# A change to a kernel

A Trainium2 kernel in raw Bass. Each change is traced through the code before it is run; then its result is given, and at the end why.

## The inputs

The reference program's inputs, by name, type and shape:

~~~text
x: float32 [6250, 128]
src: int32 [206250]
dst: int32 [206250]
edge_weight: float32 [206250]
L0_gnn_W: float32 [128, 128]
L0_gnn_W_gate: float32 [128, 1]
L0_gnn_b_gate: float32 [1]
L1_gnn_W: float32 [128, 128]
L1_gnn_b: float32 [128]
L2_gnn_W_msg: float32 [256, 128]
L2_gnn_b_msg: float32 [128]
L2_gnn_W_upd: float32 [256, 128]
L2_gnn_b_upd: float32 [128]
L3_gnn_hyperedge_weight: float32 [6250]
L3_gnn_W: float32 [128, 128]
L3_gnn_b: float32 [128]
L3_gnn_gamma: float32 [128]
L3_gnn_beta: float32 [128]
~~~

## The kernel

This version passes the check below. Parts that the changes do not touch are left out, as marked.

~~~python
from contextlib import ExitStack
import concourse.bass as bass
import numpy as np
from concourse import mybir
from concourse.bass import IndirectOffsetOnAxis
F32, I32, BF16, F16 = mybir.dt.float32, mybir.dt.int32, mybir.dt.bfloat16, mybir.dt.float16
ALU = mybir.AluOpType
ACT = mybir.ActivationFunctionType
AX = mybir.AxisListType
P = 128
NODES, EDGES = 6250, 206250
TILES = -(-NODES // P)
LAST = NODES - (TILES - 1) * P
WD = 2
WCOLS = WD * TILES
GROUPS = 25
WINDOWS = GROUPS * P
HOT = 8
# ... lines 19 to 25 stand in the diff
ROWS = P * SAMPLES
PADDED = ROWS * ALIGN + P
NO_NODE = 16384
FITS = P // ALIGN - 1
LOW = 2048.0
WIDE = P + 2
# ... lines 32 to 40 stand in the diff
        return t[:, j]
    return t[:, bass.ds(j, 1)].rearrange("p a f -> p (a f)")
def slab(t, j):
    if isinstance(j, int):
        return t[j]
    return t[bass.ds(j, 1)].rearrange("a p n -> (a p) n")
def on(j, lag=0):
# ... lines 48 to 57 stand in the diff
        body(j, 0, j)
    with eng.Fori(0, (TILES - peel) // SLOTS) as k:
        for u in range(SLOTS):
# ... lines 61 to 74 stand in the diff
    def __call__(self, ins):
        self.n += 1
        ins.then_inc(self.sem, 1)
        self.eng.wait_ge(self.sem, self.start + self.n)
def gnn_kernel(nc, x, src, dst, edge_weight, w0, wg0, bg0, w1, b1, wm, bm, wu, bu, hyper, w3, b3, gamma, beta, out):
    ctx = ExitStack()
    with ctx:
        sems = {}
        def s(name):
            if name not in sems:
                sems[name] = ctx.enter_context(nc.semaphore(name))
            return sems[name]
        place = [16512]
        def at(name, shape, dt, offset):
            size = int(np.prod(shape[1:])) * ESIZE[dt]
            return nc.alloc_sbuf_tensor_at(name, shape, dt, offset=offset), offset + -(-size // 32) * 32
        def keep(name, shape, dt):
            t, place[0] = at(name, shape, dt, place[0])
            return t
        src_pad = nc.dram_tensor("src_pad", (PADDED,), I32).ap()
# ... lines 95 to 105 stand in the diff
        w_h = keep("w_h", [P, 2, P], F32)
        w_s = keep("w_s", [P, P], F32)
        b1s = keep("b1s", [P, P], F32)
        bus = keep("bus", [P, P], F32)
        bmu = keep("bmu", [P, P], F32)
        cols = keep("cols", [P, 8], F32)
# ... lines 112 to 117 left out
        binv = keep("binv", [P, TILES], F32)
        hyp = keep("hyp", [P, TILES], F32)
        t49 = keep("t49", [P, 3, TILES], F32)
        small = keep("small", [P, SLOTS, 8], F32)
# ... lines 122 to 151 stand in the diff
        diff, o = at("diff", [P, P], I32, o)
# ... lines 153 to 159 stand in the diff
        hs0, o = at("hs0", [P, SLOTS, P], F32, o)
        hts0, o = at("hts0", [P, SLOTS, P], F32, o)
        assert o <= nc.sbuf_usable_end, o
# ... lines 163 to 169 stand in the diff
        hrow, o = at("hrow", [P, SLOTS, P], F32, o)
        upd, o = at("upd", [P, SLOTS, 2, P], F32, o)
        hbig, o2 = at("hbig", [P, 2, SET, P], F32, o)
        dbig, _ = at("dbig", [P, 2, SET, P], F32, o2)
# ... lines 174 to 182 left out
        shift, g = at("shift", [P, TILES], F32, g)
        one_hot, g = at("one_hot", [P, P], F32, g)
        dinv, g = at("dinv", [P, TILES], F32, g)
# ... lines 186 to 192 stand in the diff
            return bass.AP(ap.tensor, 0, [[0, P], [1, n]])
# ... lines 194 to 207 stand in the diff
                sp.dma_start(b[0:EDGES].rearrange("(a b) -> a b", a=15), a.rearrange("(a b) -> a b", a=15)).then_inc(s("pad_in"), 16)
            sp.wait_ge(s("pads"), 2)
            for k, b in ((1, dst_pad), (0, src_pad), (0, w_pad)):
                sp.dma_start(vec(b[EDGES:PADDED]), pad_rows[0:1, k, :]).then_inc(s("pad_in"), 16)
            sp.dma_start(X[:, 0:TILES - 1, :], x[0:(TILES - 1) * P].rearrange("(i p) f -> p i f", p=P)).then_inc(s("x_in"), 16)
            sp.wait_ge(s("x_zero"), 1)
            sp.dma_start(X[0:LAST, TILES - 1, :], x[(TILES - 1) * P:NODES]).then_inc(s("x_in"), 16)
            for to, of in ((w0g[:, 0:P], w0), (w0g[:, P:P + 1], wg0), (w3s[:], w3), (w_h[:, 0], wu[0:P]),
# ... lines 216 to 218 left out
                           (cols[:, 2:3], gamma.rearrange("(a b) -> a b", b=1)), (cols[:, 3:4], beta.rearrange("(a b) -> a b", b=1))):
                sp.dma_start(to, of).then_inc(s("weights_in"), 16)
            sp.wait_ge(s("x_zero"), 2)
            sp.dma_start(hrows[0:TILES - 1, :], hyper[0:(TILES - 1) * P].rearrange("(i p) -> i p", p=P)).then_inc(s("weights_in"), 16)
# ... lines 223 to 228 stand in the diff
                if general:
# ... lines 230 to 257 stand in the diff
                sp.dma_start(h_dram.rearrange("(i p) f -> p i f", p=P), rows_all[:]).then_inc(s("g_table"), 16)
                with sp.Fori(0, CHUNKS) as c:
                    sp.wait_ge(s("g_free"), c + (ph * (CHUNKS + 1) + 1))
                    for a, b in enumerate((src_pad, dst_pad, w_pad)):
                        sp.dma_start(edge_in[:, a:a + 1], b[bass.ds(c * P, P)].rearrange("(a b) -> a b", b=1)).then_inc(s("g_in"), 16)
# ... lines 263 to 272 stand in the diff
            g.memset(pad_rows[0:1, 0, :], 0).then_inc(s("pads"), 1)
            g.memset(pad_rows[0:1, 1, :], NO_NODE).then_inc(s("pads"), 1)
            g.memset(X[:, TILES - 1, :], 0.0).then_inc(s("x_zero"), 1)
            g.memset(hrows[:], 0.0).then_inc(s("x_zero"), 1)
            g.iota(diff[:], pattern=[[1, P]], base=0, channel_multiplier=-1).then_inc(s("iotas"), 1)
# ... lines 278 to 289 stand in the diff
                pool.wait_ge(s("meta"), GROUPS // 5)
                g.iota(gio[:], pattern=[[1, P]], base=0, channel_multiplier=0, allow_small_or_imprecise_dtypes=True)
                g.iota(shift[:], pattern=[[-P, TILES]], base=0, channel_multiplier=0, allow_small_or_imprecise_dtypes=True).then_inc(s("g_iotas"), 1)
# ... lines 293 to 301 left out
        def _(pe):
            mm, tr = nc.tensor.matmul, nc.tensor.transpose
# ... lines 304 to 308 left out
            tr(ps[:, 0, 2 * P:3 * P], wraw[:, 2], ident[:]).then_inc(s("w_ps"), 1)
# ... lines 310 to 312 left out
            mm(ps[:, 1, 2 * P:3 * P], wraw[:, 6], wraw[:, 3], start=True, stop=True).then_inc(s("w_ps"), 1)
            pe.wait_ge(s("hot_samples"), 1)
            for f in range(SAMPLES):
                last = mm(ps[:, 2, 0:GROUPS], hot_b[:, f, :], hot_g[:, f, :], start=f == 0, stop=f == SAMPLES - 1)
            last.then_inc(s("hist_ps"), 1)
            pe.wait_ge(s("hist"), 1)
# ... lines 319 to 325 stand in the diff
                    if later(j, 2):
                        pe.wait_ge(s("h0_copied"), j - 1)
                    tr(ps[:, 4 + c % 2, 0:P], hs0[:, c % SLOTS], ident[:]).then_inc(s("h0_turned"), 1)
                if on(j, 1):
                    t, d = j - 1, c - 1
                    pe.wait_ge(s("h0_copied"), t + 1)
                    if later(t, 2):
                        pe.wait_ge(s("h0_done"), t - 1)
                    mm(ps[:, 6 + d % 2, 0:P + 1], hts0[:, d % SLOTS], w0g[:], start=True, stop=True).then_inc(s("h0_mm"), 1)
            tiles_loop(pe, first_step, 1)
            with pe.Fori(0, GROUPS // 5) as k:
                for u in range(5):
                    n = k * 5 + u
                    pe.wait_ge(s("pre"), n + 1)
                    for a in range(3):
                        last = tr(ps[:, u, a * P:(a + 1) * P], pre[:, u, a], ident[:])
                    last.then_inc(s("turned"), 1)
            def general_sum(ph):
                with pe.Fori(0, CHUNKS) as c:
                    with pe.Fori(0, TILES) as j:
# ... lines 346 to 411 stand in the diff
                            pe.wait_ge(s(f"agg_ready{ph}"), t + 1)
                            if later(t, 2):
                                pe.wait_ge(s(f"aggt_ready{ph}"), t - 1)
# ... lines 415 to 417 left out
                            tr(ps[:, 4 + d % 2, 0:P], agg[:, d % SLOTS], ident[:]).then_inc(s(f"t_done{ph}"), 1)
                        if ph != 3 and on(j, 2):
# ... lines 420 to 424 left out
                            if ph == 1:
                                last = mm(o[:, 0:P], aggt[:, d % SLOTS, 0], w1t[:], start=True, stop=True)
                            elif ph == 2:
                                mm(o[:, 0:P], aggt[:, d % SLOTS, 0], w_s[:], start=True, stop=True)
                                last = mm(o[:, 0:2 * P], aggt[:, d % SLOTS, 1], w_h[:].rearrange("p a f -> p (a f)"), start=False, stop=True, skip_group_check=True)
                            else:
                                last = mm(o[:, 0:P], w3s[:], aggt[:, d % SLOTS, 0], start=True, stop=True)
                            last.then_inc(s(f"mm_done{ph}"), 1)
                    if general:
                        general_sum(ph)
                    else:
                        pe.wait_ge(s(f"h_ready{ph}"), SET if ph < 4 else TILES)
# ... lines 437 to 439 left out
            def last_step(j, k, c):
                if on(j):
# ... lines 442 to 444 left out
                    tr(ps[:, 4 + c % 2, 0:P], hrow[:, c % SLOTS], ident[:]).then_inc(s("y_turned"), 1)
            tiles_loop(pe, last_step, 0)
        @block.vector
        def _(dve):
# ... lines 449 to 455 stand in the diff
            dve.wait_ge(s("consts"), 1)
            dve.wait_ge(s("weights_in"), 16 * 17)
            v.tensor_scalar(wraw[:, 6], ones[:], cols[:, 0:1], None, ALU.mult)
# ... lines 459 to 466 left out
            ch = Chain(dve, s("dve"))
# ... lines 468 to 471 left out
            ch(v.tensor_scalar(smp[:, 1], runs, 8, None, ALU.logical_shift_right))
            ch(v.tensor_copy(smpf[:], smp[:]))
            v.tensor_tensor(hot_g[:], io_b[:, 0:GROUPS].unsqueeze(1).to_broadcast([P, SAMPLES, GROUPS]),
                            smpf[:, 1].unsqueeze(2).to_broadcast([P, SAMPLES, GROUPS]), ALU.is_equal)
# ... lines 476 to 493 stand in the diff
                c = Chain(dve, s(f"norm{ph}"))
                half = lambda a: stats[:, :, a]
                v.tensor_tensor(t49[:, 0], half(1), half(4), ALU.add)
                v.tensor_tensor(t49[:, 1], half(1), half(4), ALU.subtract)
# ... lines 498 to 500 left out
                v.scalar_tensor_tensor(t49[:, 1], t49[:, 1], 0.25, t49[:, 2], ALU.mult, ALU.add).then_inc(s(f"var{ph}"), 1)
                dve.wait_ge(s(f"std{ph}"), 1)
                c(v.reciprocal(rstd[:], t49[:, 1]))
                v.scalar_tensor_tensor(nmr[:], t49[:, 0], -0.5, rstd[:], ALU.mult, ALU.mult).then_inc(s(f"normed{ph}"), 1)
            dve.wait_ge(s("x_in"), 32)
            for j in range(TILES):
                last = v.bn_stats(stats[:, j], X[:, j])
            last.then_inc(s("stats0"), 1)
# ... lines 509 to 518 left out
            dve.wait_ge(s("h0_done"), TILES)
            with dve.Fori(0, GROUPS // 5) as k:
                for u in range(5):
# ... lines 522 to 527 left out
                    v.tensor_copy(pre[:, u, 2], field(2).bitcast(F32))
                    c(v.scalar_tensor_tensor(pre[:, u, 1], field(1), float(TILES), ri[:, u, 1], ALU.mult, ALU.add))
                    c(v.tensor_scalar(pre[:, u, 1], pre[:, u, 1], basef[:, bass.ds(n, 1)], -1.0, ALU.add, ALU.max))
# ... lines 531 to 548 stand in the diff
                c(v.tensor_copy(indeg[:], extra[:, :, 0]))
                v.tensor_scalar(t49[:, 0], indeg[:], 1.0, None, ALU.max)
                c(v.tensor_scalar(t49[:, 1], indeg[:], 0.0, None, ALU.is_gt))
                c(v.reciprocal(t49[:, 2], t49[:, 0]))
                c(v.tensor_tensor(binv[:], t49[:, 2], t49[:, 1], ALU.mult))
            def general_sum(ph):
                to, of = (0, 1) if ph in (0, 4) else (1, 0)
                v.memset(acc[:], 0.0).then_inc(s("g_free"), 1)
                dve.wait_ge(s("g_free"), ph * (CHUNKS + 1) + 1)
                with dve.Fori(0, CHUNKS) as n:
                    c = Chain(dve, s("g_chain"), (n + ph * CHUNKS) * 2)
                    dve.wait_ge(s("g_in"), (n + (ph * CHUNKS + 1)) * 48)
# ... lines 561 to 565 left out
                    v.tensor_scalar(pick[:], edge_in[:, of:of + 1], float(NODES - 1), None, ALU.min).then_inc(s("g_pick"), 1)
# ... lines 567 to 569 left out
                    with dve.Fori(0, TILES) as j:
                        v.tensor_scalar(one_hot[:], gio[:], keys[:, bass.ds(j + 2, 1)], keys[:, 1:2], ALU.is_equal, ALU.mult).then_inc(s("g_hot"), 1)
                        dve.wait_ge(s("g_mm"), (n + ph * CHUNKS) * TILES + j + 1)
                        v.tensor_tensor(row(acc, j), row(acc, j), ps[:, 0, 0:WIDE], ALU.add).then_inc(s("g_add"), 1)
                        dve.wait_ge(s("g_add"), (n + ph * CHUNKS) * TILES + j + 1)
            def layers(general):
                def hots(j, h):
                    b = h % 2
                    hot = j * TILE_HOTS + h
                    if not (isinstance(j, int) and j == 0 and h < 2):
# ... lines 580 to 586 stand in the diff
                                    meta_w[:, pairs].unsqueeze(3).to_broadcast([P, PAIRS, WEIGHTS, WCOLS, 2]), ALU.mult).then_inc(s("hot_ready"), 1)
                def add_four(t, b, g):
                    n, e = t * FOURS + g, (b + g) % 2
                    lo, hi = 4 * g, min(4 * g + 4, TILES)
                    dve.wait_ge(s("four_done"), n + 1)
# ... lines 592 to 602 stand in the diff
                if general:
                    dve.wait_ge(s("g_iotas"), 1)
                    v.memset(rows_all[:], 0.0).then_inc(s("g_zero"), 1)
                    dve.wait_ge(s("g_zero"), 1)
                    v.tensor_copy(rows_all[:, :, 0:P], H0[:]).then_inc(s("g_rows_all"), 1)
                    general_sum(0)
# ... lines 609 to 620 stand in the diff
                def split(ph):
                    if ph == 1:
                        counts_stored(dve)
                    for c in range(SET):
                        dve.wait_ge(s(f"split_h{ph}"), c + 1)
                        to = Ha[:, c * SET:(c + 1) * SET, 0:P]
                        v.tensor_copy(to, hbig[:, c % 2]).then_inc(s(f"split_hi{ph}"), 1)
# ... lines 628 to 630 left out
                        v.tensor_tensor(dbig[:, c % 2], hbig[:, c % 2], to, ALU.subtract).then_inc(s(f"split_d{ph}"), 1)
                for ph in (1, 2, 3, 4):
# ... lines 633 to 663 left out
                    def step(j, k, c, ph=ph):
# ... lines 665 to 674 left out
                        if on(j) and not general:
# ... lines 676 to 681 left out
                            elif ph == 3:
# ... lines 683 to 687 left out
                                hi = Hb[:, j, 0:P] if isinstance(j, int) else Hb[:, bass.ds(j, 1), 0:P].rearrange("p a f -> p (a f)")
# ... lines 689 to 730 left out
            flat = OT[:].rearrange("p i n -> p (i n)")
            lots = [(a, min(a + 512, NODES)) for a in range(0, NODES, 512)]
            for n, (a, z) in enumerate(lots):
                last = v.bn_stats(stats[:, n], flat[:, a:z])
# ... lines 735 to 749 left out
        def _(act):
# ... lines 751 to 759 left out
            def first_step(j, k, c):
# ... lines 761 to 764 left out
                if on(j, 2):
# ... lines 766 to 768 left out
                    a.activation(small[:, d % SLOTS, 0:1], o[:, P:P + 1], ACT.Sigmoid, bias=cols[:, 4:5]).then_inc(s("gated"), 1)
                    act.wait_ge(s("gated"), t + 1)
# ... lines 771 to 801 stand in the diff
                        if general:
                            with act.Fori(0, TILES) as i:
                                to = rows_all[:, bass.ds(i, 1), 0:P].rearrange("p a f -> p (a f)")
                                relu_row(to, i).then_inc(s("g_h"), 1)
                    if ph < 4 and not general:
                        if ph == 1:
                            counts_stored(act)
                        for c in range(SET + 1):
                            if c < SET:
                                if c >= 2:
                                    act.wait_ge(s(f"split_d{ph}"), c - 1)
                                for i in range(SET):
                                    last = relu_row(hbig[:, c % 2, i], c * SET + i)
                                last.then_inc(s(f"split_h{ph}"), 1)
                            if c:
                                act.wait_ge(s(f"split_d{ph}"), c)
                                a.activation(Ha[:, (c - 1) * SET:c * SET, P:2 * P], dbig[:, (c - 1) % 2], ACT.Copy, scale=LOW).then_inc(s(f"h_ready{ph}"), 1)
                    def step(j, k, c, ph=ph):
# ... lines 820 to 838 left out
                        if ph == 3 and on(j, 1):
                            t, d = j - 1, c - 1
                            act.wait_ge(s("e_rest"), t + 1)
                            lo = Hb[:, t, P:2 * P] if isinstance(t, int) else Hb[:, bass.ds(t, 1), P:2 * P].rearrange("p a f -> p (a f)")
# ... lines 843 to 875 left out
~~~

## The check

Each version is built for the chip and then run in the instruction-level simulator with its race detector on. The run must end, and the outputs must be finite and agree with the reference within bounds. A version can fail by a data race, a semaphore race, a deadlock, NaN or inf, wrong values, a read of memory that it has not written, or a refusal by the build. The simulator fills memory that was never written with NaN and refuses most reads of bytes that still belong to an earlier tile. The race detector takes semaphore waits and drains, with what follows from them, as order. Queue order serves between TensorE's matmuls and transposes, except in the row-tile case below; on another engine it does not order a compute instruction's write after an earlier compute instruction's read, whatever the distance. It also counts as data races, when nothing orders them, two engines on one PSUM bank and 32-partition quadrant, reads included; two matmuls from different row tiles of one tiling mode into one bank and quadrant; and two Pool instructions in which different Q7 cores both read or both write the same 16 partitions, the cores being counted from each operand's start partition. A wait on an engine's compute instruction covers its earlier compute instructions. Most reads of SBUF or PSUM bytes last written under another tensor's name are refused, padding included.

## Change 1, to the kernel above

~~~diff
--- before.py
+++ after.py
@@ -19,7 +19,7 @@
 TILE_HOTS = P // WD // HOT
 HALF = HOT // 2
 PAIRS = HOT // 2
-WEIGHTS = 3
+WEIGHTS = 2
 ALIGN = 16
 SAMPLES = 101
 RUN = ALIGN * SAMPLES
@@ -32,9 +32,14 @@
 CHUNKS = -(-EDGES // P)
 PARTS = 2 * P + 2
 EPS = 1e-5
-SLOTS = 4
+SLOTS = 6
+W_UP, H_UP = 256.0, 64.0
+W_MAX, W0_MAX = 2.0, 4.0
 SET = 7
 FOURS = -(-TILES // 4)
+HALVES = 2 * TILE_HOTS
+FIRST_HALF = -(-TILES // 2)
+SET_COLS = HALF * WD
 ESIZE = {F32: 4, I32: 4, BF16: 2, F16: 2}
 def row(t, j):
     if isinstance(j, int):
@@ -48,10 +53,10 @@
     return not isinstance(j, int) or 0 <= j - lag < TILES
 def later(j, n):
     return not isinstance(j, int) or j >= n
-def turned_at(h):
+def summed_at(h):
     return range(2 * h, min(2 * h + 2, FOURS))
-def summed_at(h):
-    return turned_at(h - 1) if h else range(0)
+def pair_at(ph, c):
+    return (ph - 1) * FIRST_HALF + c // 2
 def tiles_loop(eng, body, lag):
     peel = SLOTS + 1
     for j in range(peel):
@@ -61,14 +66,10 @@
             body(k * SLOTS + (peel + u), k, peel + u)
     for j in range(TILES, TILES + lag):
         body(j, 0, j)
-def tiles_before(ph, q):
-    return (ph - 1) * len(range(q, TILES, SLOTS))
-def pairs_loop(eng, body):
-    for j in range(3):
-        body(j, j % 2, j // 2)
-    with eng.Fori(0, (TILES - 3) // 2) as k:
-        body(k * 2 + 3, 1, k + 1)
-        body(k * 2 + 4, 0, k + 2)
+def unit_at(c, u):
+    return (c + u) % 3
+def before_at(b, c, u):
+    return (b, c, u - 2) if u >= 2 else (1 - b, c - 1, u + HALVES - 2)
 class Chain:
     def __init__(self, eng, sem, start=0):
         self.eng, self.sem, self.start, self.n = eng, sem, start, 0
@@ -95,11 +96,11 @@
         dst_pad = nc.dram_tensor("dst_pad", (PADDED,), I32).ap()
         w_pad = nc.dram_tensor("w_pad", (PADDED,), I32).ap()
         table = nc.dram_tensor("edge_table", (ROWS, 3 * P), I32).ap()
-        a_dram = nc.dram_tensor("counts", (TILES, P, TILES * P), F16).ap()
-        by_source = nc.dram_tensor("counts_by_source", (TILES, P, TILES * P), F16).ap()
+        by_source = nc.dram_tensor("counts_by_source", (TILES, P, (TILES + 1) * P), F16).ap()
+        g_dram = nc.dram_tensor("gated_parts", (TILES, P, 2 * P), F16).ap()
         X = keep("X", [P, TILES, P], F32)
         ident = keep("ident", [P, P], F32)
-        ident16 = keep("ident16", [P, P], F16)
+        minus16 = keep("minus16", [P, P], F16)
         w0g = keep("w0g", [P, P + 1], F32)
         w1t = keep("w1t", [P, P], F32)
         w3s = keep("w3s", [P, P], F32)
@@ -122,30 +123,36 @@
         flag = keep("flag", [P, 1], I32)
         fin = keep("fin", [P, 8], F32)
         base0 = place[0]
-        meta, o = at("meta", [P, 2, WINDOWS // 2, 2], BF16, base0)
-        meta_w, o = at("meta_w", [P, WINDOWS // 2, WEIGHTS, 2], BF16, o)
-        H0, o = at("H0", [P, TILES, P], F32, o)
-        iota_r, o = at("iota_r", [P, P, 2], BF16, o)
-        iota_c, o = at("iota_c", [P, WCOLS, 2], BF16, o)
+        meta, o = at("meta", [P, 2, WINDOWS // 2, 2], F16, base0)
+        meta_w, o = at("meta_w", [P, WINDOWS // 2, WEIGHTS, 2], F16, o)
+        iota_r, o = at("iota_r", [P, P, 2], F16, o)
+        iota_c, o = at("iota_c", [P, TILES, WD, 2], F16, o)
         base1 = o
-        hot_r, o = at("hot_r", [P, 2, PAIRS, P, 2], BF16, o)
-        hot_c, o = at("hot_c", [P, 2, PAIRS, 1 + WEIGHTS, WCOLS, 2], BF16, o)
-        wt, o = at("wt", [P, 2, 4, P], F32, o)
-        stage_w, o = at("stage_w", [P, 2, TILES, P], F32, o)
-        stage_a, o = at("stage_a", [P, 2, TILES, P], F16, o)
+        hot_r, o = at("hot_r", [P, 2, PAIRS, P, 2], F16, o)
+        hot_c, o = at("hot_c", [P, 2, PAIRS, 1 + WEIGHTS, WCOLS, 2], F16, o)
+        stage, o = at("stage", [P, 2, 1 + WEIGHTS, TILES, P], F16, o)
+        wt, o = at("wt", [P, 2, WEIGHTS, TILES, P], F16, o)
+        g_in, o = at("g_in", [P, 2, 2 * P], F16, o)
         assert o <= nc.sbuf_usable_end, o
-        dst_run, o = at("dst_run", [P, RUN + 1], I32, base1)
+        H0, o = at("H0", [P, TILES, P], F32, base1)
+        assert o <= base0 + 60 * 1024
+        dst_run, o = at("dst_run", [P, RUN + 1], I32, o)
+        w_run, o = at("w_run", [P, RUN], I32, o)
+        g_tmp, o = at("g_tmp", [P, SET, P], F32, o)
+        w_lim, o = at("w_lim", [P, 4], F32, o)
         viol, o = at("viol", [P, RUN], BF16, o)
         smp, o = at("smp", [P, 2, SAMPLES], I32, o)
         smpf, o = at("smpf", [P, 2, SAMPLES], BF16, o)
+        G, _ = at("G", [P, TILES, 2, P], F16, o)
         hot_b, o = at("hot_b", [P, SAMPLES, P], BF16, o)
+        assert _ <= o
         hot_g, o = at("hot_g", [P, SAMPLES, GROUPS], BF16, o)
         io_b, o = at("io_b", [P, P], BF16, o)
         before, o = at("before", [P, P], F32, o)
         ones, o = at("ones", [P, P], F32, o)
         hist, o = at("hist", [P, GROUPS], F32, o)
         tot, o = at("tot", [P, 3, GROUPS], F32, o)
-        bad, o = at("bad", [P, 4], F32, o)
+        bad, o = at("bad", [P, 8], F32, o)
         first, o = at("first", [P, GROUPS], I32, o)
         basei, o = at("basei", [P, GROUPS], I32, o)
         basef, o = at("basef", [P, GROUPS], F32, o)
@@ -153,7 +160,6 @@
         rec, o = at("rec", [P, GROUPS, 3 * P], I32, o)
         ri, o = at("ri", [P, 5, 2, P], I32, o)
         pre, o = at("pre", [P, 5, 3, P], F32, o)
-        wres, o = at("wres", [P, 5, 2, P], F32, o)
         pad_rows, o = at("pad_rows", [1, 2, PADDED - EDGES], I32, o)
         wraw, o = at("wraw", [P, 7, P], F32, o)
         hrows, o = at("hrows", [P, P], F32, o)
@@ -163,7 +169,8 @@
         h_dram = nc.dram_tensor("gathered_rows", (TILES * P, WIDE), F32).ap()
         Ha, o = at("Ha", [P, TILES, PARTS], F16, base0)
         Hb, o = at("Hb", [P, TILES, PARTS], F16, o)
-        a_tiles, o = at("a_tiles", [P, SLOTS, TILES, P], F16, o)
+        a_pairs, _ = at("a_pairs", [P, SLOTS // 2, TILES, 2, P], F16, o)
+        a_turned, o = at("a_turned", [P, SLOTS, TILES, P], F16, o)
         low, o = at("low", [P, SLOTS, P], F32, o)
         agg, o = at("agg", [P, SLOTS, P], F32, o)
         aggt, o = at("aggt", [P, SLOTS, 2, P], F32, o)
@@ -186,7 +193,10 @@
         assert g <= nc.sbuf_usable_end, g
         OT, _ = at("OT", [P, TILES, P], F32, base0)
         ps = ctx.enter_context(nc.psum_tensor("ps", [P, 8, 512], F32))
-        ps16 = ps[:].rearrange("p b n -> p (b n)").bitcast(F16).rearrange("p (b n) -> p b n", b=8)
+        def a_slot(ph, c, i):
+            if ph == 4:
+                return a_turned[:, c % SLOTS, i]
+            return a_pairs[:, pair_at(ph, c) % 3, i, c % 2]
         def vec(ap):
             return ap.rearrange("(a b) -> a b", a=1)
         def spread(ap, n):
@@ -194,14 +204,14 @@
         block = ctx.enter_context(nc.Block())
         def branch(eng, layers):
             eng.wait_ge(s("flag"), 1)
-            found = eng.value_load(flag[0:1, 0:1], min_val=0, max_val=2 * P)
+            found = eng.value_load(flag[0:1, 0:1], min_val=0, max_val=8 * P)
             with eng.If(found == 0):
                 layers(False)
             with eng.Else():
                 layers(True)
         def counts_stored(eng):
-            eng.wait_ge(s("a_stored0"), 32 * 25)
-            eng.wait_ge(s("a_stored1"), 32 * 24)
+            eng.wait_ge(s("stored0"), 16 * 25)
+            eng.wait_ge(s("stored1"), 16 * 24)
         @block.sync
         def _(sp):
             for a, b in ((dst, dst_pad), (src, src_pad), (edge_weight.bitcast(I32), w_pad)):
@@ -223,6 +233,7 @@
             sp.dma_start(hrows[TILES - 1:TILES, 0:LAST], vec(hyper[(TILES - 1) * P:NODES])).then_inc(s("weights_in"), 16)
             sp.wait_ge(s("pad_in"), 96)
             sp.dma_start(dst_run[:], bass.AP(dst_pad.tensor, 0, [[RUN, P], [1, RUN + 1]])).then_inc(s("dst_in"), 16)
+            sp.dma_start(w_run[:], bass.AP(w_pad.tensor, 0, [[RUN, P], [1, RUN]])).then_inc(s("w_in"), 16)
             for k, b in enumerate((src_pad, dst_pad, w_pad)):
                 sp.dma_start(table[:, k * P:(k + 1) * P], bass.AP(b.tensor, 0, [[ALIGN, ROWS], [1, P]])).then_inc(s("table_in"), 16)
             def layers(general):
@@ -230,28 +241,42 @@
                     for ph in range(5):
                         general_sum(ph)
                     return
-                def store_counts(j, b):
-                    sp.wait_ge(s("evacuated"), (j + 1) * 16)
-                    sp.dma_start(slab(a_dram, j), stage_a[:, b].rearrange("p i d -> p (i d)")).then_inc(s(f"a_stored{b}"), 16)
+                sp.wait_ge(s("g_parts"), SET)
+                sp.dma_start(g_dram.rearrange("i p n -> p i n"), G[:].rearrange("p i a f -> p i (a f)")).then_inc(s("g_stored"), 16)
+                sp.wait_ge(s("g_stored"), 16)
+                def hand_on(j, k, c):
+                    b = c % 2
+                    if later(j, 2):
+                        sp.wait_ge(s("four_done"), (j - 1) * FOURS)
+                    for a, done in enumerate(("hi_done", "lo_done")):
+                        part = slice(a * P, (a + 1) * P)
+                        sp.wait_ge(s(done), (j + 1) * HALVES)
+                        sp.dma_start(g_in[:, b, part], slab(g_dram, j)[:, part]).then_inc(s(f"g_loaded{b}"), 16)
+                        sp.dma_start_transpose(wt[:, b, a], stage[:, b, 1 + a].rearrange("p i d -> p (i d)")).then_inc(s(f"wt_in{b}"), 16)
                     cols = slice(j * P, (j + 1) * P) if isinstance(j, int) else bass.ds(j * P, P)
-                    sp.dma_start(by_source.rearrange("i p n -> p i n")[:, :, cols], stage_a[:, b]).then_inc(s(f"a_stored{b}"), 16)
-                pairs_loop(sp, lambda j, b, n: store_counts(j, b))
-                sp.wait_ge(s("a_stored0"), 32 * 25)
-                sp.wait_ge(s("a_stored1"), 32 * 24)
+                    sp.dma_start(by_source.rearrange("i p n -> p i n")[:, :, cols], stage[:, b, 0]).then_inc(s(f"stored{b}"), 16)
+                tiles_loop(sp, hand_on, 0)
+                counts_stored(sp)
+                sp.wait_ge(s("added"), FOURS * TILES)
                 for ph in (1, 2, 3, 4):
-                    if ph == 1:
-                        sp.wait_ge(s("added"), FOURS * TILES)
                     def step(j, k, c, ph=ph):
-                        q = c % SLOTS
-                        if on(j):
+                        if not on(j):
+                            return
+                        if ph == 4:
                             if later(j, SLOTS):
-                                sp.wait_ge(s(f"sum_done{ph}"), j - (SLOTS - 1))
+                                sp.wait_ge(s("sum_done4"), j - (SLOTS - 1))
+                            else:
+                                sp.wait_ge(s("sum_done3"), min(TILES, 46 + c // 2 * 2))
+                            sp.dma_start_transpose(a_turned[:, c % SLOTS], slab(by_source, j)[:, 0:TILES * P]).then_inc(s(f"turned_in{c % SLOTS}"), 16)
+                        elif c % 2 == 0:
+                            if later(j, SLOTS):
+                                sp.wait_ge(s(f"sum_done{ph}"), j - (SLOTS - 2))
                             elif ph > 1:
-                                sp.wait_ge(s(f"sum_done{ph - 1}"), TILES)
-                            if ph == 4:
-                                sp.dma_start_transpose(a_tiles[:, q], slab(by_source, j)).then_inc(s(f"a_in{q}"), 16)
-                            else:
-                                sp.dma_start(a_tiles[:, q].rearrange("p i d -> p (i d)"), slab(a_dram, j)).then_inc(s(f"a_in{q}"), 16)
+                                sp.wait_ge(s(f"sum_done{ph - 1}"), min(TILES, 46 + c))
+                            q = pair_at(ph, c) % 3
+                            rows = by_source.rearrange("i p n -> p i n")
+                            cols = slice(j * P, (j + 2) * P) if isinstance(j, int) else bass.ds(j * P, 2 * P)
+                            sp.dma_start(a_pairs[:, q].rearrange("p i a d -> p i (a d)"), rows[:, :, cols]).then_inc(s(f"a_in{q}"), 16)
                     tiles_loop(sp, step, 0)
             def general_sum(ph):
                 sp.wait_ge(s("g_rows_all"), ph + 1)
@@ -263,10 +288,10 @@
             branch(sp, layers)
             for g in range(6):
                 sp.wait_ge(s("x_out"), 8 * (g + 1))
-                sp.dma_start(out[g * 8 * P:(g + 1) * 8 * P].rearrange("(i p) f -> p i f", p=P), X[:, g * 8:(g + 1) * 8, :]).then_inc(s("stored"), 16)
+                sp.dma_start(out[g * 8 * P:(g + 1) * 8 * P].rearrange("(i p) f -> p i f", p=P), X[:, g * 8:(g + 1) * 8, :]).then_inc(s("out_stored"), 16)
             sp.wait_ge(s("x_out"), TILES)
-            sp.dma_start(out[(TILES - 1) * P:NODES], X[0:LAST, TILES - 1, :]).then_inc(s("stored"), 16)
-            sp.wait_ge(s("stored"), 16 * 7)
+            sp.dma_start(out[(TILES - 1) * P:NODES], X[0:LAST, TILES - 1, :]).then_inc(s("out_stored"), 16)
+            sp.wait_ge(s("out_stored"), 16 * 7)
         @block.gpsimd
         def _(pool):
             g = nc.gpsimd
@@ -278,12 +303,22 @@
             g.iota(basei[:], pattern=[[-TILES * WD * P, GROUPS]], base=0, channel_multiplier=-TILES * WD).then_inc(s("iotas"), 1)
             g.iota(io_b[:], pattern=[[1, P]], base=0, channel_multiplier=0, allow_small_or_imprecise_dtypes=True).then_inc(s("iotas"), 1)
             g.iota(iota_r[:], pattern=[[1, P], [0, 2]], base=0, channel_multiplier=0, allow_small_or_imprecise_dtypes=True).then_inc(s("iotas"), 1)
-            g.iota(iota_c[:], pattern=[[1, WCOLS], [0, 2]], base=0, channel_multiplier=0, allow_small_or_imprecise_dtypes=True).then_inc(s("iotas"), 1)
+            g.iota(iota_c[:], pattern=[[1, TILES], [TILES, WD], [0, 2]], base=0, channel_multiplier=0, allow_small_or_imprecise_dtypes=True).then_inc(s("iotas"), 1)
             pool.wait_ge(s("first_ready"), 1)
             pool.wait_ge(s("table_in"), 48)
             for n in range(GROUPS):
                 g.indirect_dma_start(out=rec[:, n, :], out_offset=None, in_=table,
                                      in_offset=IndirectOffsetOnAxis(ap=first[:, n:n + 1], axis=0)).then_inc(s("rec_in"), 16)
+            pool.wait_ge(s("h0_done"), TILES)
+            pool.wait_ge(s("hist_ps"), 1)
+            for c in range(SET):
+                if c:
+                    pool.wait_ge(s("g_parts"), c)
+                g.tensor_scalar(g_tmp[:], H0[:, c * SET:(c + 1) * SET], H_UP, None, ALU.mult).then_inc(s("g_scaled"), 1)
+                pool.wait_ge(s("g_scaled"), c + 1)
+                g.tensor_copy(G[:, c * SET:(c + 1) * SET, 0], g_tmp[:]).then_inc(s("g_high"), 1)
+                pool.wait_ge(s("g_high"), c + 1)
+                g.tensor_tensor(G[:, c * SET:(c + 1) * SET, 1], g_tmp[:], G[:, c * SET:(c + 1) * SET, 0], ALU.subtract).then_inc(s("g_parts"), 1)
             def layers(general):
                 if not general:
                     return
@@ -319,7 +354,7 @@
             mm(ps[:, 3, 0:GROUPS], before[:], hist[:], start=True, stop=True)
             mm(ps[:, 3, 32:32 + GROUPS], ones[:], hist[:], start=True, stop=True).then_inc(s("hist_ps"), 1)
             pe.wait_ge(s("bad"), 1)
-            mm(ps[:, 3, 64:65], ones[:], bad[:, 3:4], start=True, stop=True).then_inc(s("bad_ps"), 1)
+            mm(ps[:, 3, 64:65], ones[:], bad[:, 7:8], start=True, stop=True).then_inc(s("bad_ps"), 1)
             def first_step(j, k, c):
                 if on(j):
                     pe.wait_ge(s("h0_row"), j + 1)
@@ -346,66 +381,73 @@
                         pe.wait_ge(s("g_hot"), (c + ph * CHUNKS) * TILES + j + 1)
                         mm(ps[:, 0, 0:WIDE], one_hot[:], picked[:], start=True, stop=True).then_inc(s("g_mm"), 1)
             def layers(general):
-                def turn_weights(t, b, g):
-                    n, e = t * FOURS + g, (b + g) % 2
-                    if not (isinstance(t, int) and t * FOURS + g < 2):
-                        pe.wait_ge(s("wt_copied"), n - 1)
-                    for i in range(4 * g, min(4 * g + 4, TILES)):
-                        last = tr(ps[:, 4 + e, (i % 4) * P:(i % 4 + 1) * P], stage_w[:, b, i], ident[:])
-                    last.then_inc(s("wt_turned"), 1)
                 def sum_four(t, b, g):
                     n, e = t * FOURS + g, (b + g) % 2
-                    pe.wait_ge(s("wt_copied"), n + 1)
                     if not (isinstance(t, int) and t * FOURS + g < 2):
                         pe.wait_ge(s("added"), n - 1)
                     for i in range(4 * g, min(4 * g + 4, TILES)):
-                        last = mm(ps[:, 6 + e, (i % 4) * P:(i % 4 + 1) * P], wt[:, e, i % 4], row(H0, t), start=True, stop=True)
+                        o = ps[:, 6 + e, (i % 4) * P:(i % 4 + 1) * P]
+                        mm(o, wt[:, b, 0, i], g_in[:, b, 0:P], start=i % 4 == 0, stop=False, skip_group_check=True)
+                        mm(o, wt[:, b, 0, i], g_in[:, b, P:2 * P], start=False, stop=False, skip_group_check=True)
+                        last = mm(o, wt[:, b, 1, i], g_in[:, b, 0:P], start=False, stop=True, skip_group_check=True)
                     last.then_inc(s("four_done"), 1)
-                def build(j, b, behind):
-                    for h in range(TILE_HOTS):
-                        hot = j * TILE_HOTS + h
-                        pe.wait_ge(s("hot_ready"), hot + 1)
-                        for half in range(2):
-                            if not (isinstance(j, int) and j == 0 and h == 0):
-                                pe.wait_ge(s("evacuated"), hot * 2 + half - 1)
-                            for v in range(HALF):
-                                win = half * HALF + v
-                                bank, place_ = half * 2 + v // 2, (v % 2) * WCOLS
-                                both = ps[:, bank, 0:4 * WCOLS].rearrange("p (a n) -> p a n", a=2)[:, :, place_:place_ + WCOLS]
-                                weighted = ps[:, bank, 2 * WCOLS + place_:3 * WCOLS + place_]
-                                rows_ = hot_r[:, h % 2, win // 2, :, win % 2]
-                                codes = lambda a: hot_c[:, h % 2, win // 2, a, :, win % 2]
-                                mm(weighted, rows_, codes(2), start=True, stop=False)
-                                mm(weighted, rows_, codes(3), start=False, stop=True)
-                                last = mm(both, rows_, codes(slice(0, 2)), start=False, stop=True, skip_group_check=True)
-                            last.then_inc(s("unit_done"), 1)
-                        if behind:
-                            if h == 0:
-                                pe.wait_ge(s("evacuated"), j * 16)
-                            behind_step(j - 1, 1 - b, h)
-                def behind_step(t, b, h):
-                    for g in turned_at(h):
-                        turn_weights(t, b, g)
+                def take_high(b, c, u):
+                    o = ps[:, 2 * unit_at(c, u) + 1, 0:HALF * WCOLS].rearrange("p (i x) -> p i x", i=TILES)
+                    mm(o, minus16[:], stage[:, b, 1, :, u * SET_COLS:(u + 1) * SET_COLS], start=False, stop=True, skip_group_check=True).then_inc(s("low_left"), 1)
+                def half_windows(j, b, c, u):
+                    n = j * HALVES + u
+                    if later(j, 1) or u >= 2:
+                        pe.wait_ge(s("hi_done"), n - 1)
+                        take_high(*before_at(b, c, u))
+                    if later(j, 1) or u >= 3:
+                        pe.wait_ge(s("lo_done"), n - 2)
+                    h, bank = (u // 2) % 2, 2 * unit_at(c, u)
+                    for v in range(HALF):
+                        win = (u % 2) * HALF + v
+                        into = lambda k: ps[:, bank + k, 0:HALF * WCOLS].rearrange("p (i x) -> p i x", i=TILES)[:, :, v * WD:(v + 1) * WD]
+                        rows_ = hot_r[:, h, win // 2, :, win % 2]
+                        codes = lambda a: hot_c[:, h, win // 2, a, :, win % 2].rearrange("p (i d) -> p i d", i=TILES)
+                        mm(into(0), rows_, codes(0), start=v == 0, stop=True, skip_group_check=True)
+                        mm(into(1), rows_, codes(1), start=v == 0, stop=False, skip_group_check=True)
+                        last = mm(into(1), rows_, codes(2), start=False, stop=True, skip_group_check=True)
+                    last.then_inc(s("unit_done"), 1)
+                def sums(t, b, n, h):
+                    if h == 0:
+                        pe.wait_ge(s(f"wt_in{b}"), n * 32)
+                        pe.wait_ge(s(f"g_loaded{b}"), n * 32)
                     for g in summed_at(h):
                         sum_four(t, b, g)
+                def build(j, k, c):
+                    for h in range(TILE_HOTS):
+                        pe.wait_ge(s("hot_ready"), j * TILE_HOTS + (h + 1))
+                        half_windows(j, c % 2, c, 2 * h)
+                        half_windows(j, c % 2, c, 2 * h + 1)
+                        if later(j, 2):
+                            sums(j - 2, c % 2, k * (SLOTS // 2) + c // 2, h)
                 if general:
                     general_sum(0)
                 else:
-                    pairs_loop(pe, lambda j, b, n: build(j, b, not isinstance(j, int) or j > 0))
-                    pe.wait_ge(s("evacuated"), TILES * 16)
-                    for h in range(TILE_HOTS):
-                        behind_step(TILES - 1, 0, h)
+                    tiles_loop(pe, build, 0)
+                    for u in (HALVES - 2, HALVES - 1):
+                        pe.wait_ge(s("hi_done"), (TILES - 1) * HALVES + u + 1)
+                        take_high(0, TILES - 1, u)
+                    for t in (TILES - 2, TILES - 1):
+                        for h in range(TILE_HOTS):
+                            sums(t, t % 2, t // 2 + 1, h)
                 for ph in (1, 2, 3, 4):
                     moving = Hb if ph == 4 else Ha
                     def step(j, k, c, ph=ph, moving=moving):
                         q = c % SLOTS
                         if on(j) and not general:
-                            pe.wait_ge(s(f"a_in{q}"), (k + (tiles_before(ph, q) + c // SLOTS + 1)) * 16)
+                            if ph == 4:
+                                pe.wait_ge(s(f"turned_in{q}"), (k + (c // SLOTS + 1)) * 16)
+                            else:
+                                pe.wait_ge(s(f"a_in{pair_at(ph, c) % 3}"), (k + (pair_at(ph, c) // 3 + 1)) * 16)
                             if later(j, 2):
                                 pe.wait_ge(s(f"low_ready{ph}"), j - 1)
                                 pe.wait_ge(s(f"agg_ready{ph}"), j - 1)
                             for i in range(TILES):
-                                last = mm(ps[:, c % 2, 0:PARTS], a_tiles[:, q, i], moving[:, i], start=i == 0, stop=i == TILES - 1)
+                                last = mm(ps[:, c % 2, 0:PARTS], a_slot(ph, c, i), moving[:, i], start=i == 0, stop=i == TILES - 1)
                             last.then_inc(s(f"sum_done{ph}"), 1)
                         if ph != 3 and on(j, 1):
                             t, d = j - 1, c - 1
@@ -449,7 +491,7 @@
             v = nc.vector
             dve.wait_ge(s("iotas"), 5)
             v.tensor_scalar(ident[:], diff[:], 0, None, ALU.is_equal)
-            v.tensor_scalar(ident16[:], diff[:], 0, None, ALU.is_equal)
+            v.tensor_scalar(minus16[:], diff[:], 0, -1.0, ALU.is_equal, ALU.mult)
             v.tensor_scalar(before[:], diff[:], 0, None, ALU.is_gt)
             v.tensor_copy(basef[:], basei[:])
             v.memset(ones[:], 1.0).then_inc(s("consts"), 1)
@@ -476,18 +518,27 @@
             v.tensor_tensor(hot_b[:], io_b[:].unsqueeze(1).to_broadcast([P, SAMPLES, P]),
                             smpf[:, 0].unsqueeze(2).to_broadcast([P, SAMPLES, P]), ALU.is_equal).then_inc(s("hot_samples"), 1)
             v.tensor_reduce(bad[:, 0:1], viol[:], AX.X, ALU.max)
+            dve.wait_ge(s("w_in"), 16)
+            v.tensor_reduce(w_lim[:, 0:1], w_run[:].bitcast(F32), AX.X, ALU.max)
+            v.tensor_reduce(w_lim[:, 1:2], w_run[:].bitcast(F32), AX.X, ALU.min)
+            v.tensor_reduce(w_lim[:, 2:3], w0g[:, 0:P], AX.X, ALU.max)
+            ch(v.tensor_reduce(w_lim[:, 3:4], w0g[:, 0:P], AX.X, ALU.min))
+            v.tensor_scalar(bad[:, 2:3], w_lim[:, 0:1], W_MAX, None, ALU.is_gt)
+            v.tensor_scalar(bad[:, 3:4], w_lim[:, 1:2], -W_MAX, None, ALU.is_lt)
+            v.tensor_scalar(bad[:, 4:5], w_lim[:, 2:3], W0_MAX, None, ALU.is_gt)
+            v.tensor_scalar(bad[:, 5:6], w_lim[:, 3:4], -W0_MAX, None, ALU.is_lt)
             dve.wait_ge(s("hist_ps"), 1)
             v.tensor_copy(hist[:], ps[:, 2, 0:GROUPS]).then_inc(s("hist"), 1)
             dve.wait_ge(s("hist_ps"), 2)
             dve.wait_ge(s("hist"), 1)
-            v.tensor_reduce(bad[:, 1:2], hist[:], AX.X, ALU.max)
+            v.tensor_reduce(bad[:, 6:7], hist[:], AX.X, ALU.max)
             ch(v.tensor_copy(tot[:, 0], ps[:, 3, 32:32 + GROUPS]))
             ch(v.tensor_tensor_scan(tot[:, 1], ones[:, 0:GROUPS], tot[:, 0], 0.0, ALU.mult, ALU.add))
             ch(v.tensor_tensor(tot[:, 2], tot[:, 1], tot[:, 0], ALU.subtract))
             ch(v.tensor_tensor(tot[:, 1], tot[:, 2], ps[:, 3, 0:GROUPS], ALU.add))
             v.tensor_scalar(first[:], tot[:, 1], -1.0, 0.0, ALU.add, ALU.max).then_inc(s("first_ready"), 1)
-            ch(v.tensor_scalar(bad[:, 2:3], bad[:, 1:2], float(FITS), None, ALU.is_gt))
-            v.tensor_tensor(bad[:, 3:4], bad[:, 2:3], bad[:, 0:1], ALU.add).then_inc(s("bad"), 1)
+            ch(v.tensor_scalar(bad[:, 1:2], bad[:, 6:7], float(FITS), None, ALU.is_gt))
+            v.tensor_reduce(bad[:, 7:8], bad[:, 0:6], AX.X, ALU.add).then_inc(s("bad"), 1)
             dve.wait_ge(s("bad_ps"), 1)
             v.tensor_copy(flag[:], ps[:, 3, 64:65]).then_inc(s("flag"), 1)
             def norm(ph):
@@ -531,18 +582,15 @@
                     v.tensor_scalar(pre[:, u, 1], pre[:, u, 1], 255.0, None, ALU.min).then_inc(s("pre"), 1)
                 for u in range(5):
                     n = k * 5 + u
-                    c = Chain(dve, s("dve_meta"), n * 4)
+                    c = Chain(dve, s("dve_meta"), n)
                     pairs = bass.ds(n * (P // 2), P // 2)
                     flat = lambda ap: ap.rearrange("p (n b) -> p n b", b=2)
                     part = lambda a: meta[:, a, pairs] if a < 2 else meta_w[:, pairs, a - 2]
                     dve.wait_ge(s("turned"), n + 1)
                     v.tensor_copy(part(0), flat(ps[:, u, 0:P]))
                     v.tensor_copy(part(1), flat(ps[:, u, P:2 * P]))
-                    c(v.tensor_copy(part(2), flat(ps[:, u, 2 * P:3 * P])))
-                    c(v.tensor_tensor(flat(wres[:, u, 0]), flat(ps[:, u, 2 * P:3 * P]), part(2), ALU.subtract))
-                    c(v.tensor_copy(part(3), flat(wres[:, u, 0])))
-                    c(v.tensor_tensor(flat(wres[:, u, 1]), flat(wres[:, u, 0]), part(3), ALU.subtract))
-                    last = v.tensor_copy(part(4), flat(wres[:, u, 1]))
+                    c(v.tensor_scalar(part(2), flat(ps[:, u, 2 * P:3 * P]), W_UP, None, ALU.mult))
+                    last = v.scalar_tensor_tensor(part(3), flat(ps[:, u, 2 * P:3 * P]), W_UP, part(2), ALU.mult, ALU.subtract)
                 last.then_inc(s("meta"), 1)
             dve.wait_ge(s("meta"), GROUPS // 5)
             def degrees(c):
@@ -580,7 +628,7 @@
                         dve.wait_ge(s("unit_done"), hot * 2 - 2)
                     pairs = bass.ds(hot * PAIRS, PAIRS)
                     key = lambda a, n: meta[:, a, pairs].unsqueeze(2).to_broadcast([P, PAIRS, n, 2])
-                    v.tensor_tensor(hot_c[:, b, :, 0], iota_c[:].unsqueeze(1).to_broadcast([P, PAIRS, WCOLS, 2]), key(1, WCOLS), ALU.is_equal).then_inc(s("hot_codes"), 1)
+                    v.tensor_tensor(hot_c[:, b, :, 0], iota_c[:].rearrange("p i d a -> p (i d) a").unsqueeze(1).to_broadcast([P, PAIRS, WCOLS, 2]), key(1, WCOLS), ALU.is_equal).then_inc(s("hot_codes"), 1)
                     v.tensor_tensor(hot_r[:, b], iota_r[:].unsqueeze(1).to_broadcast([P, PAIRS, P, 2]), key(0, P), ALU.is_equal)
                     dve.wait_ge(s("hot_codes"), hot + 1)
                     v.tensor_tensor(hot_c[:, b, :, 1:1 + WEIGHTS], hot_c[:, b, :, 0].unsqueeze(2).to_broadcast([P, PAIRS, WEIGHTS, WCOLS, 2]),
@@ -592,11 +640,12 @@
                     if not (isinstance(t, int) and t == 0):
                         dve.wait_ge(s("added"), n - (FOURS - 1))
                     xs = X[:, lo:hi].rearrange("p i f -> p (i f)")
-                    v.tensor_tensor(xs, xs, ps[:, 6 + e, 0:(hi - lo) * P], ALU.add).then_inc(s("added"), 1)
-                def build(j, b, n):
+                    v.scalar_tensor_tensor(xs, ps[:, 6 + e, 0:(hi - lo) * P], 1.0 / (W_UP * H_UP), xs, ALU.mult, ALU.add).then_inc(s("added"), 1)
+                def build(j, k, c):
+                    b = c % 2
                     for h in range(TILE_HOTS):
                         hots(j, h)
-                        t, tb, hh = (j - 1, 1 - b, h - 2) if h >= 2 else (j - 2, b, h + TILE_HOTS - 2)
+                        t, tb, hh = (j - 2, b, h - 2) if h >= 2 else (j - 3, 1 - b, h + TILE_HOTS - 2)
                         if not isinstance(t, int) or t >= 0:
                             for g in summed_at(hh):
                                 add_four(t, tb, g)
@@ -609,12 +658,14 @@
                     v.tensor_tensor(X[:], X[:], acc[:, :, 0:P], ALU.add).then_inc(s("g_x"), 1)
                     dve.wait_ge(s("g_x"), 1)
                 else:
-                    pairs_loop(dve, build)
+                    dve.wait_ge(s("g_parts"), SET)
+                    tiles_loop(dve, build, 0)
                     for h in range(TILE_HOTS - 2, TILE_HOTS):
                         for g in summed_at(h):
-                            add_four(TILES - 2, 1, g)
-                    for g in range(FOURS):
-                        add_four(TILES - 1, 0, g)
+                            add_four(TILES - 3, 0, g)
+                    for t in (TILES - 2, TILES - 1):
+                        for g in range(FOURS):
+                            add_four(t, t % 2, g)
                     dve.wait_ge(s("added"), FOURS * TILES)
                 for j in range(TILES):
                     v.bn_stats(stats[:, j], X[:, j])
@@ -771,31 +822,28 @@
                     a.activation(row(H0, t), o[:, 0:P], ACT.Copy, scale=small[:, d % SLOTS, 0:1]).then_inc(s("h0_done"), 1)
             tiles_loop(act, first_step, 2)
             def layers(general):
-                def copy_weights(t, b, h):
-                    for g in turned_at(h):
-                        n, e = t * FOURS + g, (b + g) % 2
-                        act.wait_ge(s("wt_turned"), n + 1)
-                        if not (isinstance(t, int) and t * FOURS + g < 2):
-                            act.wait_ge(s("four_done"), n - 1)
-                        m = min(4, TILES - 4 * g)
-                        a.copy(wt[:, e, 0:m].rearrange("p i d -> p (i d)"), ps[:, 4 + e, 0:m * P]).then_inc(s("wt_copied"), 1)
-                def build(j, b, n):
-                    for u in range(TILE_HOTS * 2):
+                def low_parts(b, c, u):
+                    of = ps[:, 2 * unit_at(c, u) + 1, 0:HALF * WCOLS].rearrange("p (i x) -> p i x", i=TILES)
+                    a.copy(stage[:, b, 2, :, u * SET_COLS:(u + 1) * SET_COLS], of).then_inc(s("lo_done"), 1)
+                def build(j, k, c):
+                    b, n = c % 2, k * (SLOTS // 2) + c // 2
+                    for u in range(HALVES):
+                        if later(j, 1) or u >= 2:
+                            act.wait_ge(s("low_left"), j * HALVES + (u - 1))
+                            low_parts(*before_at(b, c, u))
                         if u == 0 and later(j, 2):
-                            act.wait_ge(s(f"a_stored{b}"), n * 32)
-                            act.wait_ge(s("wt_turned"), (j - 1) * FOURS)
-                        act.wait_ge(s("unit_done"), j * 16 + (u + 1))
-                        for k, stage in ((0, stage_a), (1, stage_w)):
-                            of = ps[:, (u % 2) * 2:(u % 2) * 2 + 2, k * 2 * WCOLS:(k + 1) * 2 * WCOLS].rearrange("p b (d i) -> p i b d", i=TILES)
-                            to = stage[:, b, :, u * 8:(u + 1) * 8].rearrange("p i (b d) -> p i b d", b=2)
-                            last = a.copy(to, of)
-                        last.then_inc(s("evacuated"), 1)
-                        if u % 2 and (not isinstance(j, int) or j):
-                            copy_weights(j - 1, 1 - b, u // 2)
+                            act.wait_ge(s(f"stored{b}"), n * 16)
+                            act.wait_ge(s(f"wt_in{b}"), n * 32)
+                        act.wait_ge(s("unit_done"), j * HALVES + (u + 1))
+                        bank = 2 * unit_at(c, u)
+                        of = ps[:, bank:bank + 2, 0:HALF * WCOLS].rearrange("p k (i x) -> p k i x", i=TILES)
+                        a.copy(stage[:, b, 0:2, :, u * SET_COLS:(u + 1) * SET_COLS], of).then_inc(s("hi_done"), 1)
                 if not general:
-                    pairs_loop(act, build)
-                    for h in range(TILE_HOTS):
-                        copy_weights(TILES - 1, 0, h)
+                    act.wait_ge(s("g_stored"), 16)
+                    tiles_loop(act, build, 0)
+                    for u in (HALVES - 2, HALVES - 1):
+                        act.wait_ge(s("low_left"), (TILES - 1) * HALVES + u + 1)
+                        low_parts(0, TILES - 1, u)
                 for ph in (1, 2, 3, 4):
                     if ph < 4:
                         std(ph)
~~~

### Trace

1. Hunks in order.
- Constants: WEIGHTS 2, SLOTS 6, HALVES 16, FIRST_HALF 25, SET_COLS 8.
- Loops: tiles_loop replaces pairs_loop; `pair_at`, `unit_at` and `before_at` are new.
- DRAM: `by_source` gets (TILES+1)*P columns, `g_dram` is new, `a_dram` goes.
- SBUF: meta, hots and `wt` become F16; `stage`, `g_in`, `w_run`, `g_tmp`, `w_lim`, `G`, `a_pairs` and `a_turned` are new; H0 moves to base1.
- SP: `hand_on`, pair loads, and transposes in phase 4.
- Pool: H0 is split into G, and `iota_c` is reordered.
- PE: units use banks 0-5 and sums use banks 6-7; `take_high` is new.
- DVE: weight limits, fp16 splitting, and adds moved to lag two. ACT: `hi_done` and `lo_done` copies.

2. Loop shape. Peel is 7 and (49-7)/6 = 7 trips, so j runs to 6*6+12 = 48 exactly. Since j = 6k+c, parity and residue mod 3 follow c. With 16 units per tile, n = 16j+u and n mod 3 = (j+u) mod 3, which is `unit_at`. For u<2, `before_at` gives (c-1+u+14) mod 3 = n-2 mod 3. The rotation is consistent.

3. Layout from base0. meta 12800, meta_w 12800, iota_r 512 and iota_c 416 put base1 at 26528. Relative to base1: hot_r 4096, hot_c 9408, stage 75264, wt 50176 and g_in 1024 end at 139968. H0 ends at base0+51616, below 61440. The preparation layout, by the printed names, ends near base0+173.5K. Its predecessor summed to about 172.9K. Some persistent lines are left out, so an exact total cannot be formed. Phase slots take 6*49*256 = 75264 bytes and fit.

4. Does G overwrite live data? It shares bytes with `hot_b` (25088 against 25856). Pool first executes `pool.wait_ge(s("hist_ps"), 1)`, issued after the sampled matmuls finish. H0 is complete through `h0_done` 49. Each rewrite of `g_tmp` waits `g_parts` c. DVE begins hots over H0 only after `g_parts` 7, and ACT begins `stage` over G only after `g_stored` 16. These overlays are closed. In the general branch `gio` and `g_tmp` could overlap, but the offsets are left out.

5. PSUM units. Each uses 392 columns of a bank. `start=v==0` clears the bank bits once; later windows overwrite, and codes(2) adds to codes(1). For n=3, PE waits `hi_done` 2, takes high of unit 1, then waits `lo_done` 1 before reusing unit 0's banks. ACT step 3 waits `low_left` 2 and reads unit 1. `take_high` has start=False on set bits, so it adds -hi to the value. No pair touches one bank unordered, and every wait is fed by an earlier step. Could the end hang? PE tail waits are 783 and 784, ACT tail waits on `low_left` are 783 and 784. Both are reached.

6. Stage reuse. At j=2, n=1: ACT waits `stored0` 16 and `wt_in0` 32, tile 0's totals. At j=7, n=3: tiles 1, 3 and 5 are counted. The preceding low copy targets the other buffer. SP at j=2 waits `four_done` 13, so `wt` and `g_in` of tile 0 are consumed. Both transposes of a tile add to 32 before PE uses either. Transposes stay on SP, one stream.

7. Sum and add order. PE sums tile j-2 in build(j); n needs `added` n-1 for its bank. DVE at h=2 adds groups 0 and 1, which PE made at h=0. At h=0 it takes group 12 of j-3. Tails add group 12 of 46, then 47 and 48, with bank parity `(b + g) % 2` equal to n. X rewrites wait `added` n-12. The count 49*13 is met.

8. Values. `iota_c` holds i+49d in the (i,d) order that stage uses. Keys to 255 are exact in F16. The hi and lo products scale by 256*64 and DVE divides by that. `w_run` is under its DMA wait; `bad[:, 0:6]` is entirely written and a chain wait precedes its reduction. The flag is at most 768, below 1024.

9. Pair slots. In phase 1, j=6 loads pair 3 into slot 0 after `sum_done` 2; PE's tile 7 waits 32 there. Phase 2's pair 25 uses slot 1, last pair 22, tiles 44-45, and waits 46. Pair 27 waits 49. Phase 4's a_turned slots 0-1 lie over pair slot 0 and wait 46; slots 2-3 wait 48; slots 4-5 wait 49. Ordering is sound.

10. Is everything each pair load reads written? Stores use `cols = slice(j * P, (j + 1) * P)` or its dynamic form, for j=0 to 48: columns 0 through 6271. The load at j=48 occurs with k=6, c=12, even, and `bass.ds(j * P, 2 * P)` covers 6144 through 6399. Allocation width 50*128 = 6400 keeps this in bounds. No printed line writes columns 6272-6399 of `by_source`; it is an internal DRAM tensor. All 49 slabs and 128 rows of that block are therefore read unwritten.

11. Does later use hide it? PE's `a_slot` for tile 48 selects `c % 2` = 0, so the odd half never reaches a matmul and output values stay unaffected. The DMA itself still reads the fill, once per phase 1, 2 and 3. Phase 4 limits itself with `[:, 0:TILES * P]`. The checking rule names a read of unwritten memory, without exempting a DMA source; whether the simulator polices a copy whose result stays unused is the uncertainty.

12. Weighing. Slots, banks and semaphore counts close. The one literal breach is the first phase's last pair load, certain on every schedule of the normal branch. The forecast is a read of never-written DRAM, with an appreciable chance that a harmless copy goes unflagged and the version passes.

Verdict before the run: it reads memory that it has not written, or goes out of bounds (chance of passing: 46 in 100).

### Result

The version produced NaN or inf.

~~~text
NonfiniteError: counts_by_source has 802816 nan elements, 50%
~~~

## Trying a fix

Step 10 found this fault. The message's 802816 is 49 slabs × 128 rows × 128 columns, the unwritten block of `counts_by_source`; its 50% is that block's share of the 256-column pair load. The block needs finite data before phase 1; one earlier store covers all three phases.

~~~diff
--- before.py
+++ after.py
@@ -244,5 +244,6 @@
                 sp.wait_ge(s("g_parts"), SET)
                 sp.dma_start(g_dram.rearrange("i p n -> p i n"), G[:].rearrange("p i a f -> p i (a f)")).then_inc(s("g_stored"), 16)
-                sp.wait_ge(s("g_stored"), 16)
+                sp.dma_start(by_source.rearrange("i p n -> p i n")[:, :, TILES * P:(TILES + 1) * P], G[:, :, 0]).then_inc(s("g_stored"), 16)
+                sp.wait_ge(s("g_stored"), 32)
                 def hand_on(j, k, c):
                     b = c % 2
@@ -840,5 +841,5 @@
                         a.copy(stage[:, b, 0:2, :, u * SET_COLS:(u + 1) * SET_COLS], of).then_inc(s("hi_done"), 1)
                 if not general:
-                    act.wait_ge(s("g_stored"), 16)
+                    act.wait_ge(s("g_stored"), 32)
                     tiles_loop(act, build, 0)
                     for u in (HALVES - 2, HALVES - 1):
~~~

The new store fills columns 6272 to 6399 with the F16 values of `G[:, :, 0]`, which `g_parts` covers, and no matmul uses them. SP waits for 32 before any pair load, and ACT waits for 32 before `stage` overwrites `G`, so both transfers are complete. No SBUF is added. The main risk is a second fault in phases 1 to 4, which the run may not have reached; the printed slot and semaphore counts close. Chance of passing: 76 in 100.

The patched version passed the check.

The run confirms that defining the pad columns clears the report and that nothing it hid fails the check; the patched version was not run on a chip. The patch gives the unwritten read defined data, but the pad holds only unused copies of `G[:, :, 0]`. The outputs are computed as before, so the patch only quiets the check. SP's `hand_on` and ACT's `build` now also wait for the second store. Loading only `P` columns for tile 48 would be another place to mend.

## Why change 1 failed

The deciding rule comes from the message: the simulator checks a DMA's source for nonfinite values even where the data copied goes unused. Before the change phases 1 to 3 loaded single slabs of `a_dram` and phase 4 those of `by_source`, which was `TILES * P` wide and fully written.

By the code a chip is not harmed, since the odd half of the last pair reaches no matmul; only the checker objects.

The trace in hindsight. Steps 10 and 11 decided the case and hold. Step 12 expected a refusal of unwritten memory; the message reports the NaN fill in the source instead. The result settles the doubt of steps 11 and 12: a copy whose result is never used is still checked. The patched version keeps the slot, bank and count logic of steps 5 to 9 and raises only the `g_stored` waits, ACT's that step 4 names and SP's before `hand_on`, from 16 to 32. Steps 3 and 4 rested partly on left-out lines: no exact space total, and the offset of `gio` unseen.

To carry over. When single-tile loads become pair loads over an odd number of tiles, compare the last load's column range with the union of the stores: padding the allocation keeps the access in bounds but does not write the padding.
